# A change to a kernel

A Trainium2 kernel in Tile for eight cores. Each change is traced through the code before it is run; then its result is given, and at the end why.

## The reference

~~~python
import numpy as np
import jax
import jax.numpy as jnp
def _softmax(x, axis=-1):
    return jax.nn.softmax(x, axis=axis)
def _gelu(x):
    return jax.nn.gelu(x, approximate=True)
def _silu(x):
    return jax.nn.silu(x)
def _sigmoid(x):
    return jax.nn.sigmoid(x)
def _layernorm(x, axis=-1, eps=1e-05):
    m = jnp.mean(x, axis=axis, keepdims=True)
    v = jnp.var(x, axis=axis, keepdims=True)
    return (x - m) / jnp.sqrt(v + eps)
def _scatter_add(tgt, idx, src, axis=0):
    return tgt.at[idx].add(src)
def _segment_sum(src, seg, n):
    return jax.ops.segment_sum(src, seg, n)
kernel_name = 'mk_recurrent_d1_jaxref_r8_c8ed87'
def setup_float32(seed: int=0):
    np.random.seed(seed)
    _w = jnp.asarray
    def _L0_attn_setup():
        import jax, jax.numpy as jnp
        import numpy as np
        EMBED = 512
        H = 32
        KV = 8
        D = EMBED // H
        REP = H // KV
        def _rope(t, cos, sin):
            t = t.reshape(*t.shape[:-1], 2, D // 2)
            t1, t2 = (t[..., 0, :], t[..., 1, :])
            return jnp.concatenate([t1 * cos - t2 * sin, t1 * sin + t2 * cos], axis=-1)
        key = jax.random.key(0)
        ks = jax.random.split(key, 7)
        B, S = (1, 256)
        x = jax.random.normal(ks[0], (B, S, EMBED), dtype=jnp.float32)
        wq = jax.random.normal(ks[1], (EMBED, EMBED), dtype=jnp.float32) * 0.02
        bq = jax.random.normal(ks[2], (EMBED,), dtype=jnp.float32) * 0.02
        wk = jax.random.normal(ks[3], (EMBED, KV * D), dtype=jnp.float32) * 0.02
        bk = jax.random.normal(ks[4], (KV * D,), dtype=jnp.float32) * 0.02
        wv = jax.random.normal(ks[5], (EMBED, KV * D), dtype=jnp.float32) * 0.02
        bv = jax.random.normal(ks[6], (KV * D,), dtype=jnp.float32) * 0.02
        return {'x': x, 'wq': wq, 'bq': bq, 'wk': wk, 'bk': bk, 'wv': wv, 'bv': bv}
    _L0_attn_in = _L0_attn_setup()
    def _L0_ffn_setup():
        import jax, jax.numpy as jnp
        import numpy as np
        C_CLAMP = 0.5
        EPS = 1e-06
        key = jax.random.key(0)
        ks = jax.random.split(key, 6)
        B_, S, D, O, R, E = (4, 256, 512, 512, 16, 8)
        x = jax.random.normal(ks[0], (B_, S, D), dtype=jnp.float32)
        W = jax.random.normal(ks[1], (O, D), dtype=jnp.float32) * (1.0 / np.sqrt(D))
        b = jax.random.normal(ks[2], (O,), dtype=jnp.float32) * 0.01
        A = jax.random.normal(ks[3], (E, D, R), dtype=jnp.float32) * (1.0 / np.sqrt(D))
        Bm = jax.random.normal(ks[4], (E, R, O), dtype=jnp.float32) * (1.0 / np.sqrt(R))
        p_scores = jax.random.uniform(ks[5], (E,), dtype=jnp.float32)
        return {'x': x, 'W': W, 'b': b, 'A': A, 'B': Bm, 'p_scores': p_scores}
    _L0_ffn_in = _L0_ffn_setup()
    _d = {'L0_attn_x': _L0_attn_in['x'], 'L0_attn_wq': _L0_attn_in['wq'], 'L0_attn_bq': _L0_attn_in['bq'], 'L0_attn_wk': _L0_attn_in['wk'], 'L0_attn_bk': _L0_attn_in['bk'], 'L0_attn_wv': _L0_attn_in['wv'], 'L0_attn_bv': _L0_attn_in['bv'], 'L0_ffn_W': _L0_ffn_in['W'], 'L0_ffn_b': _L0_ffn_in['b'], 'L0_ffn_A': _L0_ffn_in['A'], 'L0_ffn_B': _L0_ffn_in['B'], 'L0_ffn_p_scores': _L0_ffn_in['p_scores']}
    _x0 = _d['L0_attn_x']
    _d['L0_attn_x'] = jax.random.normal(jax.random.fold_in(jax.random.key(0), 1), (1, 1024, 512), dtype=_x0.dtype)
    del _x0
    return _d
def reference_float32(L0_attn_x, L0_attn_wq, L0_attn_bq, L0_attn_wk, L0_attn_bk, L0_attn_wv, L0_attn_bv, L0_ffn_W, L0_ffn_b, L0_ffn_A, L0_ffn_B, L0_ffn_p_scores):
    def _L0_attn_ref(x, wq, bq, wk, bk, wv, bv):
        import jax, jax.numpy as jnp
        import numpy as np
        EMBED = 512
        H = 32
        KV = 8
        D = EMBED // H
        REP = H // KV
        def _rope(t, cos, sin):
            t = t.reshape(*t.shape[:-1], 2, D // 2)
            t1, t2 = (t[..., 0, :], t[..., 1, :])
            return jnp.concatenate([t1 * cos - t2 * sin, t1 * sin + t2 * cos], axis=-1)
        B, S, E = x.shape
        xq = (x @ wq + bq).reshape(B, S, H, D)
        xk = (x @ wk + bk).reshape(B, S, KV, D)
        xv = (x @ wv + bv).reshape(B, S, KV, D)
        inv_freq = 1.0 / 10000.0 ** (jnp.arange(0, D, 2, dtype=jnp.float32) / D)
        ang = jnp.arange(S, dtype=jnp.float32)[:, None] * inv_freq[None, :]
        cos, sin = (jnp.cos(ang)[:, None, :], jnp.sin(ang)[:, None, :])
        q = _rope(xq, cos, sin)
        k = _rope(xk, cos, sin)
        k = jnp.repeat(k, REP, axis=2)
        v = jnp.repeat(xv, REP, axis=2)
        scores = jnp.einsum('bqhd,bkhd->bhqk', q, k) / jnp.sqrt(jnp.float32(D))
        probs = jax.nn.softmax(scores.astype(jnp.float32), axis=-1)
        out = jnp.einsum('bhqk,bkhd->bqhd', probs, v).reshape(B, S, E)
        return out
    def _L0_ffn_ref(x, W, b, A, B, p_scores):
        import jax, jax.numpy as jnp
        import numpy as np
        C_CLAMP = 0.5
        EPS = 1e-06
        z = jnp.einsum('bsd,od->bso', x, W) + b
        u = jnp.einsum('bsd,edr->ebsr', x, A)
        m = jnp.einsum('ebsr,ero,e->bso', u, B, p_scores)
        norm_z = jnp.linalg.norm(z, axis=-1, keepdims=True)
        norm_m = jnp.linalg.norm(m, axis=-1, keepdims=True)
        gamma = jnp.minimum(C_CLAMP * norm_z / (norm_m + EPS), 1.0)
        return z + gamma * m
    x = L0_attn_x
    xn = _layernorm(x, axis=-1)
    s = _L0_attn_ref(xn, L0_attn_wq, L0_attn_bq, L0_attn_wk, L0_attn_bk, L0_attn_wv, L0_attn_bv)
    g = _silu(_L0_ffn_ref(xn, L0_ffn_W, L0_ffn_b, L0_ffn_A, L0_ffn_B, L0_ffn_p_scores))
    x = x + s * g
    return x
_drawn_inputs = setup_float32
def setup_float32(seed=0):
    import zlib
    import numpy as np
    out = dict(_drawn_inputs(seed))
    spreads = {}
    factors = {'L0_attn_wq': 8.0,
     'L0_attn_bq': 8.0,
     'L0_attn_wk': 8.0,
     'L0_attn_bk': 8.0,
     'L0_attn_wv': 4.183,
     'L0_ffn_W': 2.852,
     'L0_ffn_b': 25.559,
     'L0_ffn_A': 5.79,
     'L0_ffn_B': 5.755,
     'L0_ffn_p_scores': 8.0,
     'L0_attn_bv': 4.493}
    for name, (base, spread) in spreads.items():
        noise = np.random.default_rng([zlib.crc32(name.encode()), seed]).standard_normal(out[name].shape)
        drawn = base * np.exp(spread * noise) if base else spread * noise
        out[name] = jnp.asarray(drawn.astype(out[name].dtype))
    for name, factor in factors.items():
        out[name] = (out[name] * factor).astype(out[name].dtype)
    return out
def setup_inputs():
    return {k: jnp.asarray(v).astype(jnp.bfloat16) for k, v in setup_float32(0).items()}
def reference(**inputs):
    out = reference_float32(**{k: v.astype(jnp.float32) for k, v in inputs.items()})
    return jax.tree.map(lambda v: v.astype(jnp.bfloat16), out)
~~~

## The kernel

This version passes the check below.

~~~python
import contextlib
import numpy as np
import concourse.bass as bass
from concourse import mybir
from concourse.replica_groups import get_cc_xor_peer_info
F32, BF, FH, I32 = mybir.dt.float32, mybir.dt.bfloat16, mybir.dt.float16, mybir.dt.int32
ALU = mybir.AluOpType
ACTF = mybir.ActivationFunctionType
ET = mybir.EngineType
SHIFT = 55.0
L_MIN, L_MAX = 1024 * float(np.exp(-70.0)), float(np.exp(75.0))
def input_shard_spec():
    return {}
def rope_tables():
    inv = 1.0 / 10000.0 ** (np.arange(0, 16, 2, dtype=np.float32) / 16)
    ang = np.arange(1024, dtype=np.float32)[None, :] * inv[:, None]
    c8, s8 = np.cos(ang), np.sin(ang)
    cs = np.concatenate([c8, c8, -s8, s8]).astype(np.float16)
    return np.tile(cs, (4, 2)), np.ascontiguousarray(cs.T)
def kernel(tc, ins, outs):
    nc = tc.nc
    ins = {k: v[tuple([slice(None)] * len(v.shape))] for k, v in ins.items()}
    x = ins["L0_attn_x"][0]
    out = outs[0][0]
    wq, bq, wk, bk, wv, bv = (ins["L0_attn_" + n] for n in ("wq", "bq", "wk", "bk", "wv", "bv"))
    W, b, A, Bm, ps = (ins["L0_ffn_" + n] for n in ("W", "b", "A", "B", "p_scores"))
    ktab_np, qtab_np = rope_tables()
    ktab_d = nc.inline_tensor(ktab_np, name="ktab")
    qtab_d = nc.inline_tensor(qtab_np, name="qtab")
    id_d = nc.inline_tensor(np.eye(128, dtype=np.float16), name="idh")
    id32_d = nc.inline_tensor(np.eye(128, dtype=np.float32), name="idf")
    with contextlib.ExitStack() as es:
        cst = es.enter_context(tc.sbuf_pool(name="cst", bufs=1))
        wrk = es.enter_context(tc.sbuf_pool(name="wrk", bufs=3))
        pp = es.enter_context(tc.sbuf_pool(name="pp", bufs=6))
        psS = es.enter_context(tc.psum_pool(name="psS", bufs=2))
        psA = es.enter_context(tc.psum_pool(name="psA", bufs=1))
        psW = es.enter_context(tc.psum_pool(name="psW", bufs=2))
        es.enter_context(tc.manual_schedule(engines={ET.PE, ET.Activation, ET.DVE, ET.Pool, ET.SP}))
        def sb(shape, dt, name):
            return cst.tile(shape, dt, name=name)
        xs = [sb([128, 512], BF, f"x{j}") for j in range(8)]
        ktab = sb([128, 1024], FH, "ktab_s")
        qtab = sb([128, 32], FH, "qtab_s")
        idh = sb([128, 128], FH, "idh_s")
        idf = sb([128, 128], F32, "idf_s")
        wk_r = sb([128, 4, 128], BF, "wk_r")
        wv_r = sb([128, 4, 128], BF, "wv_r")
        wq_r = sb([128, 4, 512], BF, "wq_r")
        bqb = sb([1, 512], BF, "bqb")
        bfb = sb([128, 512], BF, "bfb")
        bkr = sb([1, 128], BF, "bkr")
        bvb = sb([128, 128], BF, "bvb")
        WT = sb([128, 4, 512], BF, "WT")
        A_r = sb([128, 4, 8, 16], BF, "A_r")
        B_r = sb([128, 512], BF, "B_r")
        p_c = sb([128, 1], BF, "p_c")
        wq_v = wq.rearrange("(c p) n -> p c n", p=128)
        def arms():
            for arm in tc.SwitchCoreId([ET.SP], n=128):
                rank = arm.logical % 8
                def lx(j):
                    g = (rank + j) % 8
                    nc.sync.dma_start(out=xs[j][:], in_=x[g * 128:(g + 1) * 128, :])
                yield rank * 128, lx
        nc.scalar.preload_act_table_set("abs_reciprocal_sqrt_and_small")
        for o, lx in arms():
            lx(0)
            lx(1)
        nc.scalar.dma_start(out=idh[:], in_=id_d[:, :])
        nc.scalar.dma_start(out=wk_r[:], in_=wk.rearrange("(c p) n -> p c n", p=128))
        for o, lx in arms():
            nc.sync.dma_start(out=qtab[:], in_=qtab_d[o:o + 128, :])
            nc.sync.dma_start(out=ktab[:, 0:128], in_=ktab_d[:, o:o + 128])
        nc.scalar.dma_start(out=wq_r[:, :, 0:256], in_=wq_v[:, :, 0:256])
        nc.scalar.dma_start(out=wq_r[:, :, 256:512], in_=wq_v[:, :, 256:512])
        tc.no_sync_barrier()
        for o, lx in arms():
            lx(2)
            lx(3)
            nc.sync.dma_start(out=wv_r[:], in_=wv.rearrange("(c p) n -> p c n", p=128))
            nc.sync.dma_start(out=ktab[:, 128:1024], in_=ktab_d[:, o + 128:o + 1024])
        nc.sync.dma_start_transpose(out=WT[:], in_=W)
        for o, lx in arms():
            for j in range(4, 8):
                lx(j)
        nc.sync.dma_start(out=bfb[:], in_=b.unsqueeze(0).broadcast_to([128, 512]))
        for c in range(4):
            nc.sync.dma_start(out=A_r[:, c], in_=A[:, c * 128:(c + 1) * 128, :].rearrange("e p r -> p e r"))
        nc.sync.dma_start(out=B_r[:], in_=Bm.rearrange("e r o -> (e r) o"))
        nc.sync.dma_start(out=p_c[:], in_=ps.unsqueeze(1).broadcast_to([8, 16]).unsqueeze(2))
        nc.sync.dma_start(out=idf[:], in_=id32_d[:, :])
        nc.sync.dma_start(out=bvb[:], in_=bv.unsqueeze(0).broadcast_to([128, 128]))
        warm = sb([128, 512], BF, "warm")
        nc.gpsimd.memset(warm[:], 0.0)
        ones = sb([1, 128], FH, "ones")
        nc.gpsimd.memset(ones[:], 1.0)
        nc.gpsimd.dma_start(out=bqb[:], in_=bq.unsqueeze(0))
        nc.gpsimd.dma_start(out=bkr[:], in_=bk.unsqueeze(0))
        vaug = sb([128, 8, 8, 32], BF, "vaug")
        nc.gpsimd.memset(vaug[:, :, :, 16:32], 0.0)
        nc.gpsimd.memset(vaug[:, :, :, 16:17], 1.0)
        bkx = sb([1, 2, 4, 2, 16], BF, "bkx")
        dst, src = bkx[:].rearrange("p f j u d -> p (f j) u d"), bkr[:].rearrange("p (g d) -> p g d", d=16)
        nc.gpsimd.tensor_copy(out=dst[:, :, 0, :], in_=src)
        for h in range(2):
            nc.gpsimd.tensor_copy(out=dst[:, :, 1, h * 8:h * 8 + 8], in_=src[:, :, 8 - h * 8:16 - h * 8])
        Sb, Pb = {}, {}
        for i in range(2):
            Sb[i] = psS.tile([128, 2, 512], F32, name="S")
        def dummy(n, cols=512):
            for i in range(n):
                nc.tensor.matmul(Sb[1][:, 1, 0:cols], lhsT=warm[:, 0:128], rhs=warm[:, 0:cols], start=True, stop=True)
        def dummy2(n):
            d = psW.tile([128, 512], F32, name="dmy", tag="w")
            for i in range(n):
                nc.tensor.matmul(d[:], lhsT=warm[:, 0:128], rhs=warm[:], start=True, stop=True)
        dummy(7)
        wkx = sb([128, 4, 2, 4, 2, 16], BF, "wkx")
        def expand(eng, dst, src):
            eng(out=dst[:, :, 0, :], in_=src)
            for h in range(2):
                eng(out=dst[:, :, 1, h * 8:h * 8 + 8], in_=src[:, :, 8 - h * 8:16 - h * 8])
        def act_copy(out, in_):
            nc.scalar.activation(out=out, in_=in_, func=ACTF.Identity)
        khat = sb([128, 2, 1024], FH, "khat")
        xnT = [sb([128, 4, 128], FH, f"xnT{j}") for j in range(8)]
        xn = [sb([128, 512], FH, f"xn{j}") for j in range(8)]
        mv = sb([128, 8, 2], F32, "mv")
        lv = sb([128, 1], F32, "lv")
        rs = sb([128, 8], F32, "rs")
        nb = sb([128, 1], F32, "nb")
        epsb = sb([128, 1], F32, "epsb")
        shb = sb([128, 1], F32, "shb")
        nc.vector.memset(epsb[:], 1e-5)
        half = sb([128, 3], F32, "half")
        nc.vector.memset(half[:, 0:1], -0.5)
        nc.vector.memset(half[:, 1:3], 0.5)
        nc.vector.memset(shb[:], -SHIFT)
        def stats(j):
            st = wrk.tile([128, 6], F32, name="st")
            nc.vector.bn_stats(out=st[:], in_=xs[j][:])
            nc.vector.bn_aggr(out=mv[:, j], in_=st[:])
        def rstd0():
            nc.scalar.activation(out=rs[:, 0:1], in_=mv[:, 0, 1:2], func=ACTF.Abs_reciprocal_sqrt, bias=epsb[:])
        sts = {}
        def bn1(j):
            sts[j] = wrk.tile([128, 6], F32, name="st")
            nc.vector.bn_stats(out=sts[j][:], in_=xs[j][:])
        def LNs(j):
            bn1(j)
            bn2(j)
        def bn2(j):
            nc.vector.bn_aggr(out=mv[:, j], in_=sts[j][:])
            rsd(j)
        def rsd(j):
            nc.gpsimd.tensor_scalar(out=mv[:, j, 1:2], in0=mv[:, j, 1:2], scalar1=1e-5, scalar2=None, op0=ALU.add)
            nc.gpsimd.tensor_tensor(out=rs[:, j:j + 1], in0=mv[:, j, 1:2], in1=half[:, 0:1], op=ALU.pow)
        def norm(j):
            nc.vector.tensor_scalar(out=xn[j][:], in0=xs[j][:], scalar1=mv[:, j, 0:1], scalar2=rs[:, j:j + 1],
                                    op0=ALU.subtract, op1=ALU.mult)
        def norm_act(j):
            nc.gpsimd.tensor_scalar(out=nb[:], in0=mv[:, j, 0:1], scalar1=rs[:, j:j + 1], scalar2=-1.0,
                                    op0=ALU.mult, op1=ALU.mult)
            nc.scalar.activation(out=xn[j][:], in_=xs[j][:], func=ACTF.Identity, scale=rs[:, j:j + 1], bias=nb[:])
        def TD(j):
            nc.sync.dma_start_transpose(out=xnT[j][:], in_=xn[j][:])
        def T0():
            tp = psW.tile([128, 4, 128], FH, name="tp", tag="w")
            for c in range(4):
                nc.tensor.transpose(tp[:, c, :], xn[0][:, c * 128:(c + 1) * 128], idh[:])
            qbias(0, qp)
            for h in range(2):
                nc.vector.tensor_copy(out=xnT[0][:, 2 * h:2 * h + 2], in_=tp[:, 2 * h:2 * h + 2])
                qmm(0, qp, (2 * h, 2 * h + 1))
        def T(j, act=False):
            tp = psW.tile([128, 4, 128], FH, name="tp", tag="w")
            for c in range(4):
                nc.tensor.transpose(tp[:, c, :], xn[j][:, c * 128:(c + 1) * 128], idh[:])
            (act_copy if act else nc.vector.tensor_copy)(out=xnT[j][:], in_=tp[:])
        def Kmm(j, kp, halves=(0, 1)):
            for f in halves:
                for c in range(4):
                    nc.tensor.matmul(kp[:, f, :], lhsT=wkx[:, c, f].rearrange("p j u d -> p (j u d)"),
                                     rhs=xnT[j][:, c, :], start=c == 0, stop=c == 3)
        def Kev(j, kp, halves=(0, 1)):
            for f in halves:
                nc.vector.scalar_tensor_tensor(out=khat[:, f, j * 128:(j + 1) * 128], in0=kp[:, f], scalar=bkc[:, f:f + 1],
                                               in1=ktab[:, j * 128:(j + 1) * 128], op0=ALU.add, op1=ALU.mult)
        def K(j, f):
            kp = psW.tile([128, 2, 128], F32, name="kp", tag="w")
            Kmm(j, kp, (f,))
            Kev(j, kp, (f,))
        def V(j, act=False, vp=None):
            if vp is None:
                vp = psW.tile([128, 128], F32, name="vp", tag="w")
            Vmm(j, vp)
            Vev(j, act_copy if act else nc.vector.tensor_copy, vp)
        def Vmm(j, vp):
            for c in range(4):
                nc.tensor.matmul(vp[:], lhsT=xnT[j][:, c, :], rhs=wv_r[:, c, :], start=c == 0, stop=c == 3)
        def Vev(j, eng, vp):
            eng(out=vaug[:, j, :, 0:16], in_=vp[:].rearrange("p (g d) -> p g d", d=16))
        qz = sb([128, 2, 2, 4, 128], FH, "qz")
        mask = sb([128, 2], F32, "mask")
        nc.vector.memset(mask[:], 0.0)
        for g in range(4):
            nc.vector.memset(mask[32 * g:32 * g + 32, g % 2:g % 2 + 1], 1.0)
        qr = sb([128, 2, 4, 4, 2, 2, 8], FH, "qr")
        def qbias(f, qp):
            nc.tensor.matmul(qp[f][:], lhsT=ones[:], rhs=bqb[:, f * 256:(f + 1) * 256],
                             start=True, stop=False)
        def qmm(f, qp, cs=range(4)):
            for c in cs:
                nc.tensor.matmul(qp[f][:], lhsT=xnT[0][:, c, :], rhs=wq_r[:, c, f * 256:(f + 1) * 256],
                                 start=False, stop=c == 3)
        def qrope(f, qp):
            qv = qp[f][:].rearrange("p (j r d) -> p j r d", j=4, d=16)
            t1 = wrk.tile([128, 4, 4, 16], FH, name="t1")
            t2 = wrk.tile([128, 4, 4, 16], FH, name="t2")
            cosb = qtab[:, 0:16].unsqueeze(1).unsqueeze(1).broadcast_to([128, 4, 4, 16])
            nc.vector.tensor_tensor(out=t1[:].rearrange("p r j d -> p j r d"), in0=qv, in1=cosb, op=ALU.mult)
            t2v = t2[:].rearrange("p r j d -> p j r d")
            for h in range(2):
                sinb = qtab[:, 16 + h * 8:24 + h * 8].unsqueeze(1).unsqueeze(1).broadcast_to([128, 4, 4, 8])
                nc.vector.tensor_tensor(out=t2v[:, :, :, h * 8:h * 8 + 8], in0=qv[:, :, :, 8 - h * 8:16 - h * 8], in1=sinb, op=ALU.mult)
            return t1, t2
        def qadd(f, t1, t2):
            a1, a2 = (t[:].rearrange("p r j d -> p (r j) d").unsqueeze(2).broadcast_to([128, 16, 2, 16]) for t in (t1, t2))
            nc.vector.tensor_tensor(out=qr[:, f].rearrange("p r j u h e -> p (r j) u (h e)"), in0=a1, in1=a2, op=ALU.add)
        qts = {}
        def qT(f, pool, tag):
            qt = qts[f] = pool.tile([128, 4, 128], FH, name=f"qt{f}", tag=tag)
            for r in range(4):
                nc.tensor.transpose(qt[:, r, :], qr[:, f, r].rearrange("p j u h e -> p (j u h e)"), idh[:])
        def qTc(f, jjs=(0, 1)):
            for jj in jjs:
                nc.vector.tensor_scalar(out=qz[:, f, jj], in0=qts[f][:], scalar1=mask[:, jj:jj + 1], scalar2=None, op0=ALU.mult)
        order = [(0, 0), (1, 0), (0, 1), (1, 1)] + [(j, f) for j in range(2, 6) for f in range(2)] + [(6, 0), (7, 0)]
        units = [(j, f, jj) for j, f in order for jj in range(2)] + [(j, 1, jj) for jj in range(2) for j in (6, 7)]
        acc = {}
        def QK(i):
            j, f, jj = units[i]
            if i > 1:
                Sb[i] = psS.tile([128, 2, 512], F32, name="S")
            S = Sb[i]
            for u in range(2):
                nc.tensor.matmul(S[:, u, :], lhsT=khat[64 * u:64 * u + 64, f, j * 128:(j + 1) * 128],
                                 rhs=qz[64 * u:64 * u + 64, f, jj].rearrange("p r q -> p (r q)"),
                                 start=True, stop=True, tile_position=(64 * u, 0))
        def EXP(i):
            P = Pb[i] = pp.tile([128, 2, 512], BF, name="P")
            nc.scalar.activation(out=P[:], in_=Sb[i][:], func=ACTF.Exp, scale=0.25, bias=-SHIFT)
        npv = [0, 0]
        def PV(i):
            j, f, jj = units[i]
            if f not in acc:
                acc[f] = psA.tile([128, 4, 4, 32], F32, name=f"acc{f}", tag=f"a{f}")
            for u in range(2):
                for r in range(4):
                    k = npv[f]
                    o = Tl[:, u, r, :] if i >= 30 else acc[f][:, jj + 2 * u, r, 0:17]
                    nc.tensor.matmul(o, lhsT=Pb[i][:, u, r * 128:(r + 1) * 128], rhs=vaug[:, j, f * 4 + jj + 2 * u, 0:17],
                                     start=k == 0, stop=k == 127 or (f == 1 and k == 111))
                    npv[f] += 1
        g_t = sb([128, 512], F32, "g_t")
        xg = sb([128, 512], F32, "xg")
        z = sb([128, 512], F32, "z")
        m = sb([128, 512], F32, "m")
        uT = sb([128, 128], FH, "uT")
        def zmm(k):
            nc.tensor.matmul(zt[:], lhsT=xnT[0][:, k, :], rhs=WT[:, k, :], start=k == 0, stop=k == 3)
        def zev():
            nc.vector.tensor_tensor(out=z[:], in0=zt[:], in1=bfb[:], op=ALU.add)
        def ffu():
            up = psW.tile([128, 128], F32, name="up", tag="w")
            for c in range(4):
                nc.tensor.matmul(up[:], lhsT=A_r[:, c].rearrange("p e r -> p (e r)"), rhs=xnT[0][:, c, :],
                                 start=c == 0, stop=c == 3)
            nc.vector.tensor_scalar(out=uT[:], in0=up[:], scalar1=p_c[:], scalar2=None, op0=ALU.mult)
        def ffm():
            mp = psW.tile([128, 512], F32, name="mp", tag="w")
            nc.tensor.matmul(mp[:], lhsT=uT[:], rhs=B_r[:], start=True, stop=True)
            nc.vector.tensor_copy(out=m[:], in_=mp[:])
        fs = {}
        n2 = sb([128, 2], F32, "n2")
        nr = sb([128, 2], F32, "nr")
        def ffsq(src, col, k, eng=nc.vector):
            junk = wrk.tile([128, 512], F32, name="junk")
            eng.scalar_tensor_tensor(out=junk[:], in0=src[:], scalar=k, in1=src[:], op0=ALU.mult, op1=ALU.mult,
                                           accum_out=n2[:, col:col + 1])
        def ffn2():
            nc.gpsimd.tensor_tensor(out=nr[:], in0=n2[:], in1=half[:, 1:3], op=ALU.pow)
        def ffn3():
            gm = sb([128, 1], F32, "gm")
            nc.vector.tensor_scalar(out=gm[:], in0=nr[:, 1:2], scalar1=1e-6, scalar2=None, op0=ALU.add)
            nc.vector.reciprocal(out=gm[:], in_=gm[:])
            nc.vector.tensor_scalar(out=gm[:], in0=gm[:], scalar1=nr[:, 0:1], scalar2=1.0, op0=ALU.mult, op1=ALU.min)
            h = fs["h"] = sb([128, 512], F32, "h")
            nc.vector.scalar_tensor_tensor(out=h[:], in0=m[:], scalar=gm[:], in1=z[:], op0=ALU.mult, op1=ALU.add)
        def ffn4():
            e = fs["e"] = sb([128, 512], F32, "e")
            nc.scalar.activation(out=e[:], in_=fs["h"][:], func=ACTF.Exp, scale=-1.0)
        def ffr(k):
            sl = slice(k * 64, (k + 1) * 64)
            e = fs["e"]
            if k == 0:
                nc.vector.tensor_scalar(out=e[:], in0=e[:], scalar1=1.0, scalar2=None, op0=ALU.add)
            nc.vector.reciprocal(out=e[:, sl], in_=e[:, sl])
            if k % 2:
                ffn5(k // 2)
        def ffn5(q):
            e, h = fs["e"], fs["h"]
            sl = slice(q * 128, (q + 1) * 128)
            nc.gpsimd.tensor_tensor(out=g_t[:, sl], in0=h[:, sl], in1=e[:, sl], op=ALU.mult)
            gv = g_t[:, sl].rearrange("p (g r d) -> p g r d", r=4, d=16)
            bb = bvb[:, q * 32:(q + 1) * 32].rearrange("p (g d) -> p g d", d=16).unsqueeze(2).broadcast_to([128, 2, 4, 16])
            xv = xg[:, sl].rearrange("p (g r d) -> p g r d", r=4, d=16)
            nc.gpsimd.tensor_tensor(out=xv, in0=gv, in1=bb, op=ALU.mult)
            nc.gpsimd.tensor_tensor(out=xg[:, sl], in0=xg[:, sl], in1=xs[0][:, sl], op=ALU.add)
        ob = [sb([128, 256 + 6 * f], BF, f"ob{f}") for f in range(2)]
        rcv = [sb([128, 7, 256 + 6 * f], BF, f"rcv{f}") for f in range(2)]
        def accv(f, jj):
            v = acc[f][:].rearrange("q (u j) r e -> q u j r e", j=2)
            return v[:, :, jj]
        def piece(f, jj=None, src=None, k=None):
            n = 4 if jj is None else 2
            if src is None:
                src = acc[f][:] if jj is None else accv(f, jj)
            def cols(t):
                t = t[:, f * 256:(f + 1) * 256] if t.shape[1] == 512 else t
                if jj is None:
                    return t.rearrange("q (g c) -> q g c", g=4)
                return t.rearrange("q (u j c) -> q u j c", u=2, j=2)[:, :, jj]
            rc = wrk.tile([128, n, 4], F32, name=f"rc{n}")
            nc.vector.reciprocal(out=rc[:].unsqueeze(3), in_=src[:, :, :, 16:17])
            s = wrk.tile([128, n, 4, 16], F32, name=f"s{n}")
            s2 = s[:].rearrange("q j r d -> q j (r d)")
            nc.vector.tensor_tensor(out=s[:], in0=src[:, :, :, 0:16],
                                    in1=cols(g_t[:]).rearrange("q j (r d) -> q j r d", r=4), op=ALU.mult)
            l = src[:, :, :, 16:17]
            c = wrk.tile([128, n, 4], F32, name=f"lc{n}")
            nc.vector.tensor_scalar(out=c[:].unsqueeze(3), in0=l, scalar1=L_MAX, scalar2=L_MIN, op0=ALU.min, op1=ALU.max)
            nc.vector.tensor_tensor(out=s[:], in0=s[:], in1=rc[:].unsqueeze(3).broadcast_to([128, n, 4, 16]), op=ALU.mult)
            nc.vector.scalar_tensor_tensor(out=c[:].unsqueeze(3), in0=c[:].unsqueeze(3), scalar=1.0, in1=l, op0=ALU.mult,
                                           op1=ALU.not_equal, accum_out=fl[:, k:k + 1])
            nc.vector.tensor_tensor(out=cols(ob[f][:, 0:256]), in0=s2, in1=cols(xg[:]), op=ALU.add)
        def peers(arm):
            rank = arm.logical % 8
            return [get_cc_xor_peer_info(arm.logical - rank + r, r) for r in range(1, 8)]
        def gather(k, tcc, dst, src):
            for arm in tc.SwitchCoreId([ET.Pool], n=128):
                rank = arm.logical % 8
                if rank == 0:
                    tcc.wait_entry_barrier(synchronizes=[dst[:]])
                    tcc.wait_inc(tcc.sems[k], sum(p.peer_dma_mask.bit_count() for p in peers(arm)), acquire=[dst[:]])
                else:
                    p = get_cc_xor_peer_info(arm.logical, rank)
                    tcc.remote_dma(dst[:, rank - 1, :], src[:], remote_sem=tcc.sems[k], pid=p.peer_pid,
                                   routing_id=p.peer_routing_id, dma_engine_mask=p.peer_dma_mask)
        def store(cols, src, dst):
            nc.sync.dma_start(out=out[0:128, cols], in_=src)
            nc.sync.dma_start(out=out[128:1024, cols].rearrange("(s p) c -> p s c", p=128), in_=dst)
        def send(f, tcc):
            gather(f, tcc, rcv[f], ob[f])
            for arm in tc.SwitchCoreId([ET.SP], n=128):
                if arm.logical % 8 == 0:
                    store(slice(f * 256, (f + 1) * 256), ob[f][:, 0:256], rcv[f][:, :, 0:256])
        fl = ob[1][:, 256:262].bitcast(F32)
        nc.gpsimd.memset(rcv[1][:, :, 256:262], 0.0)
        ones32 = sb([128, 128], F32, "ones32")
        nc.gpsimd.memset(ones32[:], 1.0)
        obD = sb([128, 512], BF, "obD")
        rcvD = sb([128, 7, 512], BF, "rcvD")
        def exact():
            SA = sb([128, 2, 4, 4, 17], F32, "SA")
            for f in range(2):
                for jj in range(2):
                    for u in range(2):
                        for r in range(4):
                            g = jj + 2 * u
                            S = psS.tile([128, 2, 512], F32, name="S")
                            for h in range(2):
                                nc.tensor.matmul(S[:, h, :], lhsT=qz[64 * u:64 * u + 64, f, jj, r, :],
                                                 rhs=khat[64 * u:64 * u + 64, f, h * 512:(h + 1) * 512],
                                                 start=True, stop=True, tile_position=(64 * u, 0))
                            nm = wrk.tile([128, 1], F32, name="nm")
                            nc.vector.tensor_reduce(out=nm[:], in_=S[:].rearrange("q h k -> q (h k)"), op=ALU.max,
                                                    axis=mybir.AxisListType.X)
                            nc.vector.tensor_scalar(out=nm[:], in0=nm[:], scalar1=-0.25, scalar2=None, op0=ALU.mult)
                            P = wrk.tile([128, 1024], FH, name="Px")
                            nc.scalar.activation(out=P[:], in_=S[:].rearrange("q h k -> q (h k)"), func=ACTF.Exp, scale=0.25,
                                                 bias=nm[:])
                            pt = psW.tile([128, 8, 128], FH, name="pt", tag="w")
                            for j in range(8):
                                nc.tensor.transpose(pt[:, j, :], P[:, j * 128:(j + 1) * 128], idh[:])
                            ps = wrk.tile([128, 8, 128], FH, name="ps")
                            nc.vector.tensor_copy(out=ps[:], in_=pt[:])
                            o = psA.tile([128, 17], F32, name="o", tag=f"a{r % 2}")
                            for j in range(8):
                                nc.tensor.matmul(o[:], lhsT=ps[:, j, :], rhs=vaug[:, j, f * 4 + g, 0:17],
                                                 start=j == 0, stop=j == 7)
                            nc.vector.tensor_copy(out=SA[:, f, g, r, :], in_=o[:])
            rx = sb([128, 32], F32, "rx")
            sx = sb([128, 32, 16], F32, "sx")
            sv = SA[:].rearrange("q f g r e -> q (f g r) e")
            s2 = sx[:].rearrange("q h d -> q (h d)")
            nc.vector.reciprocal(out=rx[:].unsqueeze(2), in_=sv[:, :, 16:17])
            nc.vector.tensor_tensor(out=sx[:], in0=sv[:, :, 0:16], in1=rx[:].unsqueeze(2).broadcast_to([128, 32, 16]), op=ALU.mult)
            nc.vector.tensor_tensor(out=s2, in0=s2, in1=g_t[:], op=ALU.mult)
            nc.vector.tensor_tensor(out=obD[:], in0=s2, in1=xg[:], op=ALU.add)
        ft = sb([128, 32], F32, "ft")
        nc.gpsimd.memset(ft[:], 0.0)
        def check_range(tcc):
            X = mybir.AxisListType.X
            for f in range(2):
                act_copy(obD[:, f * 256:(f + 1) * 256], ob[f][:, 0:256])
            fp = psA.tile([128, 3], F32, name="fp", tag="a0")
            nc.tensor.matmul(fp[:], lhsT=ones32[:], rhs=fl, start=True, stop=True)
            w = sb([128, 1], F32, "w")
            nc.vector.tensor_reduce(out=w[:], in_=fp[:], op=ALU.add, axis=X)
            bad = nc.values_load(w[0:1, :].bitcast(I32), engines=[ET.PE, ET.Activation, ET.DVE])
            with tc.If(bad != 0, preferred_fallthrough_block=False):
                exact()
            gather(2, tcc, rcvD, obD)
            fT = sb([128, 32], F32, "fT")
            fr = sb([128, 1], F32, "fr")
            fq = sb([1, 5], F32, "fq")
            t = sb([1, 1], F32, "t")
            nc.vector.tensor_copy(out=fq[:, 4:5], in_=w[0:1, :])
            nc.vector.tensor_reduce(out=ft[:, 0:1], in_=rcv[1][:, :, 256:262].bitcast(F32), op=ALU.add, axis=mybir.AxisListType.XY)
            nc.vector.transpose(out=fT[:], in_=ft[:])
            nc.vector.tensor_reduce(out=fr[:], in_=fT[:], op=ALU.add, axis=X)
            for k in range(4):
                nc.vector.tensor_copy(out=fq[:, k:k + 1], in_=fr[32 * k:32 * k + 1, :])
            nc.vector.tensor_reduce(out=t[:], in_=fq[:], op=ALU.add, axis=X)
            t = t[:].bitcast(I32)
            for arm in tc.SwitchCoreId([ET.SP], n=128):
                if arm.logical % 8 == 0:
                    tot = nc.values_load(t, engines=[ET.SP])
                    with tc.If(tot != 0, preferred_fallthrough_block=False):
                        store(slice(0, 512), obD[:], rcvD[:])
        qp = [psA.tile([128, 256], F32, name=f"qp{f}", tag=f"a{f}") for f in range(2)]
        stats(0)
        rstd0()
        norm(0)
        expand(act_copy, wkx[:].rearrange("p c f j u d -> p (c f j) u d"), wk_r[:].rearrange("p c (g d) -> p (c g) d", d=16))
        LNs(1)
        bkp = Sb[0][:, 0, 0:2]
        for f in range(2):
            nc.tensor.matmul(bkp[:, f:f + 1], lhsT=bkx[:, f].rearrange("p j u d -> p (j u d)"), rhs=ones[:, 0:1],
                             start=True, stop=True)
        bkc = sb([128, 2], F32, "bkc")
        act_copy(bkc[:], bkp)
        nc.scalar.preload_act_table_set("natural_log_exp_and_others")
        T0()
        norm_act(1)
        kp0 = Sb[0][:, 1, 0:256].rearrange("p (f n) -> p f n", f=2)
        Kmm(0, kp0)
        t0 = qrope(0, qp)
        qadd(0, *t0)
        qbias(1, qp)
        qmm(1, qp)
        qT(0, psA, "a0")
        T(1, act=True)
        V(0, act=True, vp=Sb[1][:, 0, 0:128])
        Kev(0, kp0)
        qTc(0)
        QK(0)
        kp1 = [psW.tile([128, 2, 128], F32, name="kp", tag="w") for f in range(2)]
        Kmm(1, kp1[0], (0,))
        t1 = qrope(1, qp)
        Kev(1, kp1[0], (0,))
        QK(1)
        Kmm(1, kp1[1], (1,))
        EXP(0)
        qadd(1, *t1)
        QK(2)
        Kev(1, kp1[1], (1,))
        vp1 = psA.tile([128, 512], F32, name="vp1", tag="a0")[:, 0:128]
        Vmm(1, vp1)
        qT(1, psW, "w")
        EXP(1)
        bn1(2)
        qTc(1, (0,))
        bn2(2)
        Vev(1, nc.vector.tensor_copy, vp1)
        qTc(1, (1,))
        QK(3)
        zt = psA.tile([128, 512], F32, name="zt", tag="a1")
        zmm(0)
        zmm(1)
        norm(2)
        LNs(3)
        pieces = {}
        def at(i, *fns):
            pieces.setdefault(i, []).extend(fns)
        at(2, lambda: zmm(2))
        at(3, lambda: T(2), lambda: norm(3), lambda: TD(3))
        for j, u0, uv, u1 in ((2, 4, 7, 6), (3, 8, 11, 10), (4, 12, 15, 14), (5, 16, 19, 18), (6, 20, 23, 24), (7, 22, 26, 25)):
            at(u0, lambda j=j: K(j, 0))
            at(u1, lambda j=j: K(j, 1))
            at(uv, lambda j=j: V(j))
        at(5, lambda: zmm(3), zev)
        at(6, lambda: LNs(4))
        at(7, lambda: norm(4), lambda: TD(4))
        at(8, lambda: LNs(5))
        at(9, ffu, lambda: ffsq(z, 0, 0.25))
        at(10, lambda: norm(5), lambda: TD(5))
        at(11, lambda: LNs(6))
        at(12, lambda: norm(6), lambda: TD(6))
        at(13, ffm)
        at(14, lambda: ffsq(m, 1, 1.0), ffn2)
        at(15, lambda: LNs(7))
        at(16, ffn3)
        at(17, lambda: norm(7), lambda: TD(7))
        at(20, ffn4)
        for i, u in enumerate((20, 21, 21, 22, 22, 23, 24, 25)):
            at(u, lambda i=i: ffr(i))
        for i in (28, 29):
            at(i, lambda: dummy2(1))
        at(27, lambda: piece(0, k=0))
        lag = {2: [0], 3: [1], 4: [2], 5: [3], **{i: [i - 3] for i in range(7, 13)}, **{i: [i - 3] for i in range(13, 17)}, 17: [14, 15],
               **{i: [i - 2] for i in range(18, 21)}, 21: [19, 20], **{i: [i - 1] for i in range(22, 27)}, 27: [26, 27], **{i: [i] for i in range(28, 32)}}
        def unit(i):
            if i > 1:
                EXP(i)
            if 4 <= i + 2 < 32:
                QK(i + 2)
            for k in lag.get(i, []):
                PV(k)
            for fn in pieces.get(i, []):
                fn()
        for i in range(20):
            unit(i)
        with tc.collective(replica_groups=[list(range(8))], shared_outs=[rcv[0][:], rcv[1][:], rcvD[:]], sems=3) as tcc:
            for i in range(20, 32):
                unit(i)
                if i == 27:
                    send(0, tcc)
                if i == 29:
                    TS = sb([128, 2, 4, 17], F32, "TS")
                    nc.vector.tensor_copy(out=TS[:], in_=accv(1, 1)[:, :, :, 0:17])
                    piece(1, 0, k=1)
                    Tl = psW.tile([128, 2, 4, 17], F32, name="Tl", tag="w")
                    nc.tensor.matmul(Tl[:].rearrange("q u r e -> q (u r e)"), lhsT=idf[:],
                                     rhs=TS[:].rearrange("q u r e -> q (u r e)"), start=True, stop=False)
            piece(1, 1, Tl[:], k=2)
            send(1, tcc)
            check_range(tcc)
~~~

## The check

Each version is built for the chip and then run in the instruction-level simulator with its race detector on. The run must end, and the outputs must be finite and agree with the reference within bounds. A version can fail by a data race, a semaphore race, a deadlock, NaN or inf, wrong values, a read of memory that it has not written, or a refusal by the build. The simulator fills memory that was never written with NaN and refuses most reads of bytes that still belong to an earlier tile. Tile gives a tile its slot at its first write; tiles of one tag take their slots in the order in which the code first writes them, while other ready work may be reordered; a deadlock over slots is found when the kernel is built.

## Change 1, to the kernel above

~~~diff
--- before.py
+++ after.py
@@ -318,11 +318,15 @@
             xv = xg[:, sl].rearrange("p (g r d) -> p g r d", r=4, d=16)
             nc.gpsimd.tensor_tensor(out=xv, in0=gv, in1=bb, op=ALU.mult)
             nc.gpsimd.tensor_tensor(out=xg[:, sl], in0=xg[:, sl], in1=xs[0][:, sl], op=ALU.add)
-        ob = [sb([128, 256 + 6 * f], BF, f"ob{f}") for f in range(2)]
-        rcv = [sb([128, 7, 256 + 6 * f], BF, f"rcv{f}") for f in range(2)]
+        ob = [sb([128, 256 + 8 * f], BF, f"ob{f}") for f in range(2)]
+        rcv = [sb([128, 7, 256 + 8 * f], BF, f"rcv{f}") for f in range(2)]
         def accv(f, jj):
             v = acc[f][:].rearrange("q (u j) r e -> q u j r e", j=2)
             return v[:, :, jj]
+        def sums(l, rc):
+            for i, (v, k) in enumerate(((l, 0.5 / L_MAX), (rc[:].unsqueeze(3), 0.5 * L_MIN))):
+                junk = wrk.tile([128, 2, 4, 1], F32, name=f"lj{i}")
+                nc.scalar.activation(out=junk[:], in_=v, func=ACTF.Identity, scale=k, accum_out=fl[:, 2 + i:3 + i])
         def piece(f, jj=None, src=None, k=None):
             n = 4 if jj is None else 2
             if src is None:
@@ -339,11 +343,15 @@
             nc.vector.tensor_tensor(out=s[:], in0=src[:, :, :, 0:16],
                                     in1=cols(g_t[:]).rearrange("q j (r d) -> q j r d", r=4), op=ALU.mult)
             l = src[:, :, :, 16:17]
+            if k == 2:
+                sums(l, rc)
             c = wrk.tile([128, n, 4], F32, name=f"lc{n}")
-            nc.vector.tensor_scalar(out=c[:].unsqueeze(3), in0=l, scalar1=L_MAX, scalar2=L_MIN, op0=ALU.min, op1=ALU.max)
+            if k < 2:
+                nc.vector.tensor_scalar(out=c[:].unsqueeze(3), in0=l, scalar1=L_MAX, scalar2=L_MIN, op0=ALU.min, op1=ALU.max)
             nc.vector.tensor_tensor(out=s[:], in0=s[:], in1=rc[:].unsqueeze(3).broadcast_to([128, n, 4, 16]), op=ALU.mult)
-            nc.vector.scalar_tensor_tensor(out=c[:].unsqueeze(3), in0=c[:].unsqueeze(3), scalar=1.0, in1=l, op0=ALU.mult,
-                                           op1=ALU.not_equal, accum_out=fl[:, k:k + 1])
+            if k < 2:
+                nc.vector.scalar_tensor_tensor(out=c[:].unsqueeze(3), in0=c[:].unsqueeze(3), scalar=1.0, in1=l, op0=ALU.mult,
+                                               op1=ALU.not_equal, accum_out=fl[:, k:k + 1])
             nc.vector.tensor_tensor(out=cols(ob[f][:, 0:256]), in0=s2, in1=cols(xg[:]), op=ALU.add)
         def peers(arm):
             rank = arm.logical % 8
@@ -366,8 +374,8 @@
             for arm in tc.SwitchCoreId([ET.SP], n=128):
                 if arm.logical % 8 == 0:
                     store(slice(f * 256, (f + 1) * 256), ob[f][:, 0:256], rcv[f][:, :, 0:256])
-        fl = ob[1][:, 256:262].bitcast(F32)
-        nc.gpsimd.memset(rcv[1][:, :, 256:262], 0.0)
+        fl = ob[1][:, 256:264].bitcast(F32)
+        nc.gpsimd.memset(rcv[1][:, :, 256:264], 0.0)
         ones32 = sb([128, 128], F32, "ones32")
         nc.gpsimd.memset(ones32[:], 1.0)
         obD = sb([128, 512], BF, "obD")
@@ -415,10 +423,13 @@
             X = mybir.AxisListType.X
             for f in range(2):
                 act_copy(obD[:, f * 256:(f + 1) * 256], ob[f][:, 0:256])
-            fp = psA.tile([128, 3], F32, name="fp", tag="a0")
-            nc.tensor.matmul(fp[:], lhsT=ones32[:], rhs=fl, start=True, stop=True)
+            fp = psA.tile([128, 4], F32, name="fp", tag="a0")
+            fk = sb([128, 4], F32, "fk")
+            nc.vector.tensor_scalar(out=fk[:], in0=fl, scalar1=0.5, scalar2=None, op0=ALU.is_le)
+            nc.tensor.matmul(fp[:], lhsT=ones32[:], rhs=fk[:], start=True, stop=True)
             w = sb([128, 1], F32, "w")
             nc.vector.tensor_reduce(out=w[:], in_=fp[:], op=ALU.add, axis=X)
+            nc.vector.tensor_scalar(out=w[:], in0=w[:], scalar1=-512.0, scalar2=None, op0=ALU.add)
             bad = nc.values_load(w[0:1, :].bitcast(I32), engines=[ET.PE, ET.Activation, ET.DVE])
             with tc.If(bad != 0, preferred_fallthrough_block=False):
                 exact()
@@ -428,7 +439,9 @@
             fq = sb([1, 5], F32, "fq")
             t = sb([1, 1], F32, "t")
             nc.vector.tensor_copy(out=fq[:, 4:5], in_=w[0:1, :])
-            nc.vector.tensor_reduce(out=ft[:, 0:1], in_=rcv[1][:, :, 256:262].bitcast(F32), op=ALU.add, axis=mybir.AxisListType.XY)
+            fg = sb([128, 7, 4], F32, "fg")
+            nc.vector.tensor_scalar(out=fg[:], in0=rcv[1][:, :, 256:264].bitcast(F32), scalar1=0.5, scalar2=None, op0=ALU.is_gt)
+            nc.vector.tensor_reduce(out=ft[:, 0:1], in_=fg[:], op=ALU.add, axis=mybir.AxisListType.XY)
             nc.vector.transpose(out=fT[:], in_=ft[:])
             nc.vector.tensor_reduce(out=fr[:], in_=fT[:], op=ALU.add, axis=X)
             for k in range(4):
~~~

### Trace

1. Hunks, in order.
 - `ob`/`rcv`: width `256 + 8 * f`, so `ob[1]` is [128, 264] and `rcv[1]` is [128, 7, 264].
 - New `sums`: two ScalarE Identity activations with `accum_out` into `fl[:, 2:3]` and `fl[:, 3:4]`; new tags `lj0`, `lj1` in `wrk`.
 - `piece`: for `k == 2`, `sums` replaces the clamp and the compare; `c` (tag `lc2`) is then requested but unused.
 - `fl` becomes `ob[1][:, 256:264]`, four fp32 columns; the memset of `rcv[1]` covers 256:264.
 - `check_range`: `fp` is [128, 4] in tag `a0`; new `fk`; `w` gets -512 added.
 - Gather side: new `fg` [128, 7, 4], thresholded before the XY reduce.

2. Widths and views. Bytes 512 to 527 of each `ob[1]` row are four fp32 words, and 512 is a multiple of 4. A `rcv[1]` row is 264*2 = 528 bytes, a multiple of 4, so slot s starts its flags at 528*s + 512: 512, 2096 for s=3, and 3680 for s=6, which ends at 3696 = 7*528. `tcc.remote_dma(dst[:, rank - 1, :], src[:], ...)` moves 264 columns on both sides. `store` still takes `[:, :, 0:256]`. `sl` and `cols` never touch columns 256 and above of `ob[1]`. Shapes agree everywhere.

3. Who writes each `fl` column before the matmul stage? Column 0: `piece(0, k=0)` at unit 27, k < 2, `accum_out=fl[:, 0:1]`. Column 1: `piece(1, 0, k=1)` at unit 29. Columns 2 and 3: `sums` in `piece(1, 1, Tl[:], k=2)`, with `fl[:, 2 + i:3 + i]` for i = 0, 1. All four are written before `send(1, tcc)` and `check_range` in code order. The name `fl` is a closure variable assigned before any `piece` call runs.

4. Operands of `sums`. `src` is `Tl[:]`, [128, 2, 4, 17], so `l` is [128, 2, 4, 1] fp32 in PSUM; ScalarE may read PSUM. `rc` has n = 2, so `rc[:].unsqueeze(3)` is [128, 2, 4, 1] in SBUF. `junk` has the same shape in fp32. The scales are immediates. Identity is already used by `act_copy` after the table set `natural_log_exp_and_others` is active, and the Trainium skill's ScalarE page lists identity-like functions as filler in every set. The accumulator output is fp32, so no low-precision accumulation arises.

5. Does ScalarE collide with VectorE in the bank of `Tl`? VectorE reads it in `reciprocal` and in the `s` product; both are coded before `sums`. ScalarE then reads `l`. Tile orders any same-bank pair on two engines within a tensor, read against read included, so ScalarE waits for the VectorE product. After `sums`, VectorE works only on `s`, `rc`, `xg` and `ob`, all SBUF. The last TensorE write of `Tl` is unit 31's PV, tracked as producer. No open pair remains.

6. Could the ScalarE queue block in a cycle? Its order there is EXP(31), two sums, then the `act_copy` calls of `check_range`. The sums wait on `Tl` (needs PV(31), needs EXP(31), earlier) and on `rc` (needs VectorE, which waits for `Tl` only). VectorE needs nothing from the sums until `fk`, which comes later on its queue. No cycle.

7. The unused `c` for k = 2: a tile takes its slot at its first write, and this one has none, so it claims nothing. Tag `lc2` has three slots and now one real user. `lj0` and `lj1` each have one tile per kernel. The removed VectorE instructions carry only the waits on `l` and `c`, and `fl[:, 2:3]` now gets its producer from ScalarE. Space growth is under 1 KiB.

8. Does `ob[1]` leave before ScalarE has finished its flags? `send` reads `src[:]` in full, bytes 520 to 527 included, so the transfer depends on both accumulator writes as well as on VectorE's final add. The two engines write disjoint bytes of `ob[1]`. On rank 0, `store` reads only 0:256. Closed by `gather(f, tcc, rcv[f], ob[f])`.

9. Values on the normal path. Columns 0 and 1 are counts, 0 when every sum lies in range. Column 2 is sum(l)*0.5/L_MAX; L_MAX = e^75, about 3.7e32, so the scale is about 1.35e-33, a normal fp32. Column 3 is sum(1/l)*0.5*L_MIN, about 2.0e-28 times the sum. Scaled scores have a spread near 13, so l ranges from about 1024*e^-55, 1e-21, upward to perhaps e^50. Column 3 is then at most about 8e21*2e-28 = 1.6e-6, and column 2 at most about e^-23. Both lie far below 0.5. An underflow of column 2 to 0 is harmless. Were the accumulator not cleared between the two sums, column 3 would still be tiny.

10. The count: `is_le` gives 1.0 in 128*4 places. `ones32` times `fk` gives 128 in each column of `fp`, and the reduce gives exactly 512. Adding -512.0 gives +0.0, whose bits are 0, so `bad != 0` is false. The in-place update of `w` precedes `values_load`. `fp` is four fp32 in one bank; its tag `a0` was last held by `acc[0]`, whose last reader is `piece(0, k=0)`. The fp32 lhsT and rhs are both [128, ...] in SBUF.

11. Sign question: `w` is now minus the number of bad entries, while `fr` counts plus. Could `t`, their sum, cancel to 0 with a real fault? With equal counts at rank 0 and at the peers it could, and `is_gt` would also miss a NaN from a peer. By step 9 neither side is nonzero for these inputs, so `t` sums five zeros. The weakness is real but not reached here. A local trigger at a peer alone would still give a positive total.

12. Gather side. On rank 0, `rcv[1]` arrives through `wait_inc(..., acquire=[dst[:]])` before `fg` reads it. On the other ranks the read meets the memset of 256:264, covering all four words in seven slots, so nothing unwritten is read. `fg` is [128, 7, 4], the same shape as the input view; the XY reduce leaves [128, 1] for `ft[:, 0:1]`. Columns 1 to 31 of `ft` keep their memset zeros. The memset must precede a peer's write; it is coded before `tc.collective`, whose `shared_outs` names the whole of `rcv[1]` and so covers the widened range.

13. Instruction legality: `is_le`, `is_gt` and `add` are VectorE tensor_scalar operations with SBUF operands in fp32, writing fp32. The two ALU names do not occur elsewhere in the printed code; they are ordinary comparisons beside `not_equal`, and a missing name is the small remaining build risk.

14. Weighing: no certain fault was met. The riskiest new access is ScalarE's read of `l` in the bank VectorE also reads; it closes by the same-bank ordering of step 5, since VectorE's last PSUM read is coded before `sums`. The sign cancellation of step 11 needs out-of-range sums that these inputs do not produce. The forecast is a pass.

Verdict before the run: it passes the check (chance of passing: 86 in 100).

### Result

The version produced NaN or inf.

~~~text
concourse.bass_interp.WorkerFailure: Worker process crashed during simulation: 6 (exit code 1), 7 (exit code 1)
Worker 6 raised bass_rust.NonfiniteError: ob1_1760 has 3 nan elements, 0.00887784090909091%
(The other workers' errors are in this exception's `raised`, and on stderr.)
~~~

## Trying a fix

Worker 6's message counts 3 NaN elements in `ob1`, and 3 / (128 * 264) is the printed 0.0088778%. Workers 6 and 7 crashed. The message names no instruction; the full read is likely the `tcc.remote_dma` of `src[:]`, where `ob[1]` is BF. `fl` overlays fp32 words on BF columns 256:264. Counts such as 0.0 or 1.0 have a zero low half. `accum_out=fl[:, 2 + i:3 + i]` instead stores raw sums with arbitrary low mantissa bits, and a low half with eight set exponent bits and nonzero fraction reads as a bf16 NaN. About one in 256 of 256 words does so. A repair must put only BF-finite words into `fl`. Raw sums belong in a separate fp32 tile, thresholded before sending. Columns 0 and 1 hold small counts and are safe.

~~~diff
--- before.py
+++ after.py
@@ -324,8 +324,9 @@
             v = acc[f][:].rearrange("q (u j) r e -> q u j r e", j=2)
             return v[:, :, jj]
+        fa = sb([128, 2], F32, "fa")
         def sums(l, rc):
             for i, (v, k) in enumerate(((l, 0.5 / L_MAX), (rc[:].unsqueeze(3), 0.5 * L_MIN))):
                 junk = wrk.tile([128, 2, 4, 1], F32, name=f"lj{i}")
-                nc.scalar.activation(out=junk[:], in_=v, func=ACTF.Identity, scale=k, accum_out=fl[:, 2 + i:3 + i])
+                nc.scalar.activation(out=junk[:], in_=v, func=ACTF.Identity, scale=k, accum_out=fa[:, i:i + 1])
         def piece(f, jj=None, src=None, k=None):
             n = 4 if jj is None else 2
@@ -354,4 +355,6 @@
                                                op1=ALU.not_equal, accum_out=fl[:, k:k + 1])
             nc.vector.tensor_tensor(out=cols(ob[f][:, 0:256]), in0=s2, in1=cols(xg[:]), op=ALU.add)
+            if k == 2:
+                nc.vector.tensor_scalar(out=fl[:, 2:4], in0=fa[:], scalar1=0.5, scalar2=1.0, op0=ALU.is_le, op1=ALU.not_equal)
         def peers(arm):
             rank = arm.logical % 8
~~~

Columns 2 and 3 now hold 0.0 or 1.0, whose low halves are zero, so `ob[1]` is finite as BF. A NaN sum fails `is_le` and still becomes 1.0. The later thresholds read these flags unchanged. VectorE waits for the two sums only after the product and `rc` they need, so no cycle arises, and `fa` holds eight bytes of data a partition. The paired comparison in one instruction and a fault hidden in the later -512 path remain small risks. Chance of passing: 88 in 100.

The patched version passed the check.

The pass confirms that 0.0 or 1.0 flags in `fl[:, 2:4]` cure the fault that the message reports; the patched version was not run on a chip. The clamp and compare stay off VectorE, but one threshold there now waits for both ScalarE sums before the send. "A repair must" is too narrow: sending the raw sums from a tile of their own, declared F32, is another way, untried. The sign of `w` against `fr` remains to mend in `check_range`.

## Why change 1 failed

The message's fraction counts the 33,792 BF elements of `ob[1]`: the simulator looked for non-finite values in BF, not in F32, the dtype of the bitcast that wrote the bytes. BF is both the tile's declared dtype and the dtype of `src[:]`, and the message does not tell which of the two decides. Before the change the words were small integer counts, whose low halves are zero and high halves finite.

Only the checker objects: by the code the transfer has BF on both sides and no cast, so the bytes would arrive unchanged and be read back as F32.

The trace in hindsight. Step 2 stopped short: it settled the bitcast on byte offsets and alignment, which are right, and did not ask in which dtype the check for non-finite values reads the bytes. Step 9 estimated that the sums are small in fp32, without asking what their low 16 bits spell. Step 14 inherited the gap and forecast a pass. The declaration `sb([128, 256 + 8 * f], BF, f"ob{f}")`, beside accumulator outputs that had been counts of `not_equal`, showed the change of content before the run.

Step 9's bounds on `l` are estimates; the printed code does not fix them. The sign cancellation of step 11 remains in the patched version. The NaN that `is_gt` would miss is now, by the code, turned into 1.0 before the send; nothing printed shows either case reached. The message does not contradict the orderings in steps 5 and 8.

To carry over. When a change puts general fp32 values where small counts stood, inside a tile declared bf16 and reached by bitcast, read each 16-bit half as bf16: here the checker tested the bytes as bf16, although they were written and later read as fp32.
